# A change to a kernel

A Trainium2 kernel in Tile for eight cores. Each change is traced through the code before it is run; then its result is given, and at the end why.

## The kernel

This version passes the check below.

~~~python
import numpy as np
import ml_dtypes
import concourse.bass as bass
import concourse.tile as tile
from concourse import mybir
from concourse.libnrt import PhysicalAddress
from concourse.replica_groups import get_dma_mask_from_physical
from concourse.libnrt import logical_to_physical_core_id
F32 = mybir.dt.float32
BF16 = mybir.dt.bfloat16
ALU = mybir.AluOpType
ACTF = mybir.ActivationFunctionType
C_DECAY = 0.01 * 0.01
NH = 16
E = 8
def input_shard_spec():
    return {"L0_attn_x": (("core_a", "core_b"), None, None)}
def _tables():
    u = np.arange(256)
    c = C_DECAY
    pos = np.exp(c * u)
    neg = np.exp(-c * u)
    rows = np.concatenate([pos, neg])[None, :].astype(np.float32)
    scale = 1.0 / (np.sqrt(np.float32(128.0)) + 1e-8)
    p = np.arange(128)
    cst = np.zeros((128, 260), np.float32)
    for t in (0, 1):
        v = 128 * t + p
        f = pos if t == 0 else neg
        d = np.exp(-c * np.abs(v[:, None] - v[None, :]))
        cst[:, 128 * t:128 * t + 128] = d / (f[v][:, None] * f[v][None, :])
    for q in range(128):
        cst[q, 256 + (q % 32) // 8] = scale
    return rows, cst
def kernel(tc, ins, outs):
    nc = tc.nc
    out = outs[0]
    rows_np, cst_np = _tables()
    rows_d = nc.inline_tensor(rows_np)
    cst_d = nc.inline_tensor(cst_np)
    id_d = nc.inline_tensor(np.eye(128).astype(ml_dtypes.bfloat16))
    ET = mybir.EngineType
    with (
        tc.sbuf_pool(name="c", bufs=1) as cp,
        tc.sbuf_pool(name="w", bufs=2) as wp,
        tc.psum_pool(name="big", bufs=3) as pbig,
        tc.psum_pool(name="sm", bufs=2) as psm,
        tc.manual_schedule(engines={ET.PE, ET.DVE, ET.Activation, ET.Pool, ET.SP}),
    ):
        def S(shape, dt, name):
            return cp.tile(shape, dt, name=name)
        def PF(name):
            return psm.tile([128, 512], F32, name=name, tag="sm")
        def PB(name):
            return psm.tile([128, 512], BF16, name=name, tag="sm")
        V, A, G, T, Y = nc.vector, nc.scalar, nc.gpsimd, nc.tensor, nc.sync
        x_bf = S([128, 4, 128], BF16, "x_bf")
        dec = S([128, 512], F32, "dec")
        ident = S([128, 128], BF16, "ident")
        cst = S([128, 260], F32, "cst")
        diag = cst[:, 0:256]
        mask4 = cst[:, 256:260]
        wr = S([8, 128], BF16, "wr")
        W1T = [S([128, 1, 2048], BF16, "W1Ta"), S([128, 1, 2048], BF16, "W1Tb")]
        W2T = S([128, 4, 1024], BF16, "W2T")
        b1 = S([128, 128], BF16, "b1")
        wqkv = S([128, 4, 128], BF16, "wqkv")
        wd = S([128, 32], BF16, "wd")
        wu = S([32, 256], BF16, "wu")
        br = S([128, 8], BF16, "br")
        lnw = S([128, 128], BF16, "lnw")
        lnb = S([128, 128], BF16, "lnb")
        b2 = S([8, 128], BF16, "b2")
        zb = S([128, 512], BF16, "zb")
        ones = S([128, 128], BF16, "ones")
        mhalf = S([128, 4], F32, "mhalf")
        eps = S([128, 1], F32, "eps")
        junk = S([128, 1], F32, "junk")
        vA = S([128, 4, NH, 9], BF16, "vA")
        gat = [S([128, 8, 128], BF16, "gat0"), S([128, 8, 128], BF16, "gat1")]
        w1v = ins["L0_ffn_W1"].rearrange("e f h -> (e f) h")
        w2v = ins["L0_ffn_W2"].rearrange("e h f -> (e h) f")
        def row(nm, n):
            return ins[nm].rearrange("(o e) -> o e", o=1).to_broadcast([128, n])
        V.memset(eps[:], 1e-5)
        V.memset(zb[:], 0.0)
        Y.dma_start(out=x_bf[:], in_=ins["L0_attn_x"][0].rearrange("(a p) d -> p a d", p=128))
        Y.dma_start(out=W1T[0][:], in_=w1v[0:2048, :], transpose=True)
        A.dma_start(out=ident[:], in_=id_d[:, :])
        A.activation(junk[:], eps[:], ACTF.Sqrt)
        for g in range(4):
            G.dma_start(out=b1[32 * g:32 * g + 32, :], in_=ins["L0_ffn_b1"].rearrange("e (c f) -> (e c) f", f=128))
        G.dma_start(out=wr[:], in_=ins["L0_ffn_Wr"][:, :])
        for i in (1, 2):
            G.dma_start(out=wqkv[:, i, :], in_=ins["L0_attn_" + ("Wq", "Wk", "Wv")[i]][:, :])
        G.dma_start(out=wd[:], in_=ins["L0_attn_W_down_kv"][:, :])
        G.memset(ones[:], 1.0)
        G.memset(mhalf[:], -0.5)
        hv = V.snap(V.partition_id() % 2)
        ht = T.snap(T.partition_id() % 2)
        Y.dma_start(out=W1T[1][:], in_=w1v[2048:4096, :], transpose=True)
        Y.dma_start(out=W2T[:], in_=w2v[:, :], transpose=True)
        def own(hr, t):
            return x_bf[:, bass.ds(hr * 2 + t, 1), :]
        def oth(hr, t):
            return x_bf[:, bass.ds((1 - hr) * 2 + t, 1), :]
        wps = pbig.tile([128, 1024], F32, name="wps", tag="big")
        for i in range(6):
            T.matmul(wps[:, 0:512], zb[:, 0:128], zb[:], start=True, stop=True)
        st = S([128, 4, 6], F32, "st")
        mv = S([128, 4, 2], F32, "mv")
        ve = S([128, 4], F32, "ve")
        rstd = S([128, 4], F32, "rstd")
        xn = S([128, 4, 128], BF16, "xn")
        xnT = S([128, 512], BF16, "xnT")
        for t in range(2):
            V.bn_stats(st[:, t:t + 1, :], own(hv, t))
        for t in range(2):
            V.bn_aggr(mv[:, t, :], st[:, t, :])
        A.activation(ve[:, 0:2], mv[:, 0:2, 1], ACTF.Sqrt, bias=eps[:])
        V.reciprocal(rstd[:, 0:2], ve[:, 0:2])
        for t in range(2):
            V.tensor_scalar(xn[:, t:t + 1, :], own(hv, t), mv[:, t, 0:1], rstd[:, t:t + 1], ALU.subtract, ALU.mult)
        wrT = S([128, 8], BF16, "wrT")
        xT = S([128, 256], BF16, "xT")
        psx = PB("ps_x")
        T.transpose(psx[:, 256:264], wr[:], ident[0:8, 0:8])
        for t in range(2):
            T.transpose(psx[:, t * 128:(t + 1) * 128], own(ht, t), ident[:])
        gT = S([128, E, 4, 256], BF16, "gT")
        hps = {}
        def up_bias(e):
            for k in range(2):
                hps[e + k] = pbig.tile([128, 4, 256], F32, name="hp", tag="big")
                for m in range(2):
                    g = 32 * (2 * k + m)
                    r = g + (e + k) * 4 + 2 * m
                    T.matmul(hps[e + k][:, 2 * m:2 * m + 2, :], b1[g:g + 32, :], ident[g:g + 32, r:r + 2].unsqueeze(2).to_broadcast([32, 2, 256]), start=True, stop=False)
        def up_mm(e):
            for c in range(4):
                f0 = (e % 4) * 512 + c * 128
                T.matmul(hps[e][:, c, :], W1T[e // 4][:, 0, f0:f0 + 128], xnT[:, 0:256], start=False, stop=(c % 2 == 1))
        def gelu(e):
            A.activation(gT[:, e, :, :], hps[e][:], ACTF.Gelu)
        G.dma_start(out=wu[:, 0:128], in_=ins["L0_attn_W_up_k"][:, :])
        G.dma_start(out=wu[:, 128:256], in_=ins["L0_attn_W_up_v"][:, :])
        G.dma_start(out=br[:], in_=row("L0_ffn_br", 8))
        G.dma_start(out=wqkv[:, 0, :], in_=ins["L0_attn_Wq"][:, :])
        up_bias(0)
        psn = PB("ps_n")
        for t in range(2):
            T.transpose(psn[:, t * 128:(t + 1) * 128], xn[:, t, :], ident[:])
        V.tensor_copy(xnT[:, 0:256], psn[:, 0:256])
        up_mm(0)
        up_mm(1)
        gelu(0)
        gelu(1)
        V.tensor_copy(wrT[:], psx[:, 256:264])
        V.tensor_copy(xT[:], psx[:, 0:256])
        for t in range(2):
            V.bn_stats(st[:, 2 + t:3 + t, :], oth(hv, t))
        for t in range(2):
            V.bn_aggr(mv[:, 2 + t, :], st[:, 2 + t, :])
        V.tensor_scalar_add(ve[:, 2:4], mv[:, 2:4, 1], 1e-5)
        G.tensor_tensor(rstd[:, 2:4], ve[:, 2:4], mhalf[:, 0:2], ALU.pow)
        G.dma_start(out=dec[:], in_=rows_d[0:1, :].to_broadcast([128, 512]))
        G.dma_start(out=cst[:], in_=cst_d[:, :])
        G.memset(vA[:], 1.0)
        G.dma_start(out=b2[:], in_=ins["L0_ffn_b2"][:, :])
        G.dma_start(out=lnb[:], in_=row("L0_ffn_ln_b", 128))
        G.dma_start(out=lnw[:], in_=row("L0_ffn_ln_w", 128))
        G.dma_start(out=wqkv[:, 3, :], in_=ins["L0_attn_Wo"][:, :])
        hg = G.snap(G.partition_id() % 2)
        Sm = S([128, 8], F32, "Sm")
        lg = S([128, 2, 8], F32, "lg")
        lt = S([128, 2, 8], F32, "lt")
        mx = S([128, 2, 8], F32, "mx")
        dd = S([128, 2], F32, "dd")
        th = S([128, 2], F32, "th")
        w2 = S([128, 2], F32, "w2")
        cw = S([128, 8, 2], F32, "cw")
        cwb = S([128, 2, 8], BF16, "cwb")
        cwT = S([8, 256], BF16, "cwT")
        rps = PF("rps")
        T.matmul(rps[:, 0:8], ones[:], wrT[:], start=True, stop=True)
        for a in range(2):
            T.matmul(rps[:, 8 + a * 8:16 + a * 8], xT[:, a * 128:(a + 1) * 128], wrT[:], start=True, stop=True)
        sT = S([128, 128], BF16, "sT")
        aT = S([32, 128], BF16, "aT")
        mkv = S([128, 256], BF16, "mkv")
        pss = PF("ps_s")
        T.matmul(pss[:, 0:128], wqkv[:, 1, :], ident[:], start=True, stop=False)
        T.matmul(pss[:, 0:128], wqkv[:, 2, :], ident[:], start=False, stop=True)
        V.tensor_copy(Sm[:], rps[:, 0:8])
        V.tensor_copy(sT[:], pss[:, 0:128])
        for a in range(2):
            V.scalar_tensor_tensor(lt[:, a, :], Sm[:], mv[:, a, 0:1], rps[:, 8 + a * 8:16 + a * 8], ALU.mult, ALU.subtract, reverse1=True)
        up_bias(2)
        up_mm(2)
        psa = PF("ps_a")
        T.matmul(psa[0:32, 0:128], wd[:], sT[:], start=True, stop=True)
        V.tensor_copy(aT[:], psa[0:32, 0:128])
        for t in range(2):
            V.tensor_scalar(xn[:, 2 + t:3 + t, :], oth(hv, t), mv[:, 2 + t, 0:1], rstd[:, 2 + t:3 + t], ALU.subtract, ALU.mult)
        up_mm(3)
        gelu(2)
        gelu(3)
        psm_ = PF("ps_m")
        T.matmul(psm_[:, 0:256], aT[:], wu[:], start=True, stop=True)
        V.tensor_copy(mkv[:], psm_[:, 0:256])
        pst = PB("ps_t")
        for t in range(2):
            T.transpose(pst[:, t * 128:(t + 1) * 128], xn[:, 2 + t, :], ident[:])
        V.tensor_copy(xnT[:, 256:512], pst[:, 0:256])
        for a in range(2):
            V.scalar_tensor_tensor(lg[:, a, :], lt[:, a, :], rstd[:, a:a + 1], br[:], ALU.mult, ALU.add)
        for a in range(2):
            V.max(mx[:, a, :], lg[:, a, :])
        up_bias(4)
        up_mm(4)
        qsb = S([128, 2, 256], BF16, "qsb")
        qm = S([128, 2, 4, 256], BF16, "qm")
        qps = PF("qps")
        T.matmul(qps[:, 0:256], wqkv[:, 0, :], xnT[:, 0:256], start=True, stop=True)
        kT = S([128, 512], BF16, "kT")
        kps = PF("kps")
        T.matmul(kps[:], mkv[:, 0:128], xnT[:], start=True, stop=True)
        up_mm(5)
        gelu(4)
        gelu(5)
        dself = dec[:].rearrange("p (b u) -> p b u", b=4)[:, 0::3, :]
        V.tensor_tensor(qsb[:, 0, :].rearrange("p (b u) -> p b u", b=2), qps[:, 0:256].rearrange("p (b u) -> p b u", b=2), dself, ALU.mult)
        V.tensor_tensor(qsb[:, 1, :], qps[:, 0:256], dec[:, bass.ds(hv * 256, 256)], ALU.mult)
        V.tensor_tensor(kT[:, 0:256].rearrange("p (b u) -> p b u", b=2), kps[:, 0:256].rearrange("p (b u) -> p b u", b=2), dself, ALU.mult)
        V.scalar_tensor_tensor(kT[:, 256:512], kps[:, 256:512], float(np.exp(-C_DECAY * 256.0)), dec[:, bass.ds((1 - hv) * 256, 256)], ALU.mult, ALU.mult)
        V.tensor_sub(dd[:], mx[:, :, 0], mx[:, :, 1])
        vps = PF("vps")
        for t in range(4):
            T.matmul(vps[:, t * 128:(t + 1) * 128], xnT[:, t * 128:(t + 1) * 128], mkv[:, 128:256], start=True, stop=True)
        for j in range(4):
            V.tensor_scalar(qm[:, :, j, :], qsb[:], mask4[:, j:j + 1], None, ALU.mult)
        up_bias(6)
        up_mm(6)
        up_mm(7)
        gelu(6)
        A.activation(th[:], dd[:], ACTF.Tanh, scale=0.5)
        gelu(7)
        V.tensor_copy(vA[:, :, :, 0:8], vps[:].rearrange("p (t h d) -> p t h d", t=4, h=NH))
        V.tensor_scalar(w2[:], th[:], -0.5, 0.5, ALU.mult, ALU.add)
        for a in range(2):
            V.tensor_scalar(lt[:, a, :], lg[:, a, :], mx[:, a, 1:2], w2[:, a:a + 1], ALU.is_ge, ALU.mult)
            V.tensor_scalar(cw[:, :, a], lg[:, a, :], mx[:, a, 0:1], th[:, a:a + 1], ALU.is_ge, ALU.mult)
        V.tensor_add(cw[:], cw[:], lt[:].rearrange("p a e -> p e a"))
        V.tensor_copy(cwb[:], cw[:].rearrange("p e a -> p a e"))
        acc = S([128, 2, 128], F32, "acc")
        xnf = S([128, 2, 128], F32, "xnf")
        xlb = S([128, 2, 128], F32, "xlb")
        for a in range(2):
            G.tensor_scalar(xnf[:, a:a + 1, :], own(hg, a), mv[:, a, 0:1], rstd[:, a:a + 1], ALU.subtract, ALU.mult)
        for a in range(2):
            G.tensor_tensor(xlb[:, a:a + 1, :], own(hg, a), lnb[:].unsqueeze(1), ALU.add)
        for a in range(2):
            G.memset(gat[a][:], 0.0)
        base = S([128, 2, 128], F32, "base")
        fin = [S([128, 128], BF16, "fin0"), S([128, 128], BF16, "fin1")]
        oT = S([128, 2, 128], BF16, "oT")
        yps, tmps = {}, {}
        def moe_b2():
            psc = PB("ps_cw")
            for a in range(2):
                T.transpose(psc[0:8, a * 128:(a + 1) * 128], cwb[:, a, :], ident[:])
            V.tensor_copy(cwT[:], psc[0:8, 0:256])
            yp = PF("yb")
            for a in range(2):
                T.matmul(yp[:, a * 128:(a + 1) * 128], cwT[:, a * 128:(a + 1) * 128], b2[:], start=True, stop=True)
            V.tensor_add(acc[:], xnf[:], yp[:, 0:256].rearrange("p (a d) -> p a d", a=2))
        def moe_down(e):
            if e % 2 == 0:
                yps[e // 2] = psm.tile([128, 4, 128], F32, name="yp", tag="sm")
            yp = yps[e // 2]
            for a in range(2):
                for c in range(4):
                    T.matmul(yp[:, (e % 2) * 2 + a, :], gT[:, e, c, a * 128:(a + 1) * 128], W2T[:, c, e * 128:(e + 1) * 128], start=(c == 0), stop=(c == 3))
        def moe_add(k):
            tmp = wp.tile([128, 4, 128], F32, name="tmp", tag="tmp")
            V.tensor_tensor(tmp[:], yps[k][:], cw[:, 2 * k:2 * k + 2, :].rearrange("p e a -> p (e a)").unsqueeze(2).to_broadcast([128, 4, 128]), ALU.mult)
            for q in range(2):
                G.tensor_tensor(acc[:], acc[:], tmp[:, 2 * q:2 * q + 2, :], ALU.add)
        def moe_fin():
            st2 = S([128, 2, 6], F32, "st2")
            mv2 = S([128, 2, 2], F32, "mv2")
            ve2 = S([128, 2], F32, "ve2")
            rs2 = S([128, 2], F32, "rs2")
            for a in range(2):
                V.bn_stats(st2[:, a, :], acc[:, a, :])
            for a in range(2):
                V.bn_aggr(mv2[:, a, :], st2[:, a, :])
            V.tensor_scalar_add(ve2[:], mv2[:, :, 1], 1e-12)
            G.tensor_tensor(rs2[:], ve2[:], mhalf[:, 0:2], ALU.pow)
            V.scalar_tensor_tensor(base[:, 0, :], acc[:, 0, :], mv2[:, 0, 0:1], lnw[:], ALU.subtract, ALU.mult)
            V.scalar_tensor_tensor(base[:, 0, :], base[:, 0, :], rs2[:, 0:1], xlb[:, 0, :], ALU.mult, ALU.add)
            G.tensor_scalar(base[:, 1, :], acc[:, 1, :], mv2[:, 1, 0:1], rs2[:, 1:2], ALU.subtract, ALU.mult)
            G.tensor_tensor(base[:, 1, :], base[:, 1, :], lnw[:], ALU.mult)
            G.tensor_tensor(base[:, 1, :], base[:, 1, :], xlb[:, 1, :], ALU.add)
        tiles = []
        for a in range(2):
            n = [(a, 2, 0), (a, 2, 1), (a, 3, 0), (a, 3, 1), (a, 1 - a, 0), (a, 1 - a, 1)]
            d = [(a, a, 0), (a, a, 1)]
            tiles += [n[0], n[1], n[2], d[0], n[3], d[1], n[4], n[5]]
        NT = len(tiles)
        sps, exs, ops = {}, {}, {}
        def scores(i):
            a, kt, gp = tiles[i]
            var = 1 if kt >= 2 else 0
            sp = pbig.tile([128, 2, 4, 128], F32, name="sp", tag="big")
            sps[i] = sp
            for gg in range(2):
                g = gp * 2 + gg
                T.matmul(sp[:, gg, :, :], kT[32 * g:32 * g + 32, kt * 128:(kt + 1) * 128], qm[32 * g:32 * g + 32, var, :, a * 128:(a + 1) * 128], start=True, stop=True)
            if kt == a:
                V.tensor_tensor(sp[:].rearrange("p g j u -> p (g j) u"), sp[:].rearrange("p g j u -> p (g j) u"), diag[:, a * 128:(a + 1) * 128].unsqueeze(1).to_broadcast([128, 8, 128]), ALU.mult)
        def expo(i):
            ex = wp.tile([128, 8, 128], BF16, name="ex", tag="ex", bufs=4)
            exs[i] = ex
            A.activation(ex[:], sps[i][:].rearrange("p g j u -> p (g j) u"), ACTF.Exp)
        def av(i):
            a, kt, gp = tiles[i]
            if i % 8 == 0:
                ops[a] = PF("op")
            for hh in range(8):
                head = gp * 8 + hh
                T.matmul(ops[a][:, head * 9:head * 9 + 9], exs[i][:, hh, :], vA[:, kt, head, :], start=(i % 8 == 0 and hh == 0), stop=(i % 8 == 7 and hh == 7))
        rcs, ons = {}, {}
        def fin1(a):
            ov = ops[a][:, 0:144].rearrange("p (h d) -> p h d", d=9)
            rc = wp.tile([128, NH, 1], F32, name="rc", tag="rc")
            V.reciprocal(rc[:], ov[:, :, 8:9])
            on = wp.tile([128, NH, 8], BF16, name="on", tag="on")
            V.tensor_tensor(on[:], ov[:, :, 0:8], rc[:].to_broadcast([128, NH, 8]), ALU.mult)
            ons[a] = on
        def fin2(a):
            ps = PB("ps_ot")
            T.transpose(ps[:, 0:128], ons[a][:].rearrange("p h d -> p (h d)"), ident[:])
            V.tensor_copy(oT[:, a, :], ps[:, 0:128])
        def fin3(a):
            ps = PF("ps_f")
            T.matmul(ps[:, 0:128], oT[:, a, :], wqkv[:, 3, :], start=True, stop=True)
            V.tensor_add(fin[a][:], ps[:, 0:128], base[:, a, :])
        outv = out.rearrange("b s d -> (b s) d").rearrange("(r a p) d -> a p r d", r=8, p=128)
        def gather(cc, a):
            recv = cc.sems[a]
            for arm in tc.SwitchCoreId([ET.Pool]):
                rank = arm.logical % 8
                dst = arm.logical - rank
                me = arm.pa.phys
                dphys = logical_to_physical_core_id(dst, arm.node_id_4)
                dpa = PhysicalAddress.from_phys(dphys, node_id=arm.node_id_4)
                mask = get_dma_mask_from_physical(me, dphys)
                cc.remote_dma(gat[a][:, rank, :], fin[a][:], remote_sem=recv, pid=dpa.pnc, routing_id=dpa.rid, dma_engine_mask=mask)
                if rank == 0:
                    tot = 0
                    for r in range(8):
                        tot += bin(get_dma_mask_from_physical(logical_to_physical_core_id(dst + r, arm.node_id_4), dphys)).count("1")
                    cc.wait_inc(recv, tot, acquire=[gat[a][:]])
            Y.dma_start(out=outv[a], in_=gat[a][:])
        def warm(n):
            for _ in range(n):
                T.matmul(ops[1][:, 256:512], zb[:, 0:128], zb[:, 0:256], start=False, stop=False)
        with tc.collective(replica_groups=[list(range(8))], shared_outs=[gat[0][:], gat[1][:]], sems=2) as cc:
            extra = {
                0: [(moe_down, 2)],
                1: [(moe_down, 3), (moe_add, 1)],
                2: [(moe_down, 4)],
                3: [(moe_down, 5), (moe_add, 2)],
                4: [(moe_down, 6)],
                5: [(moe_down, 7), (moe_add, 3)],
                6: [(warm, 4), (fin2, 0)],
                7: [],
            }
            scores(0)
            scores(1)
            moe_b2()
            moe_down(0)
            moe_down(1)
            moe_add(0)
            expo(0)
            expo(1)
            for k in range(8):
                if k < 7:
                    scores(2 * k + 2)
                    scores(2 * k + 3)
                if k == 7:
                    fin3(0)
                    gather(cc, 0)
                av(2 * k)
                for f, arg in extra[k]:
                    f(arg)
                av(2 * k + 1)
                if k == 3:
                    fin1(0)
                if k == 5:
                    moe_fin()
                if k < 7:
                    expo(2 * k + 2)
                    expo(2 * k + 3)
            fin1(1)
            fin2(1)
            fin3(1)
            gather(cc, 1)
~~~

## The check

Each version is built for the chip and then run in the instruction-level simulator with its race detector on. The run must end, and the outputs must be finite and agree with the reference within bounds. A version can fail by a data race, a semaphore race, a deadlock, NaN or inf, wrong values, a read of memory that it has not written, or a refusal by the build. The simulator fills memory that was never written with NaN and refuses most reads of bytes that still belong to an earlier tile. Tile gives a tile its slot at its first write; tiles of one tag take their slots in the order in which the code first writes them, while other ready work may be reordered; a deadlock over slots is found when the kernel is built.

## Change 1, to the kernel above

~~~diff
--- before.py
+++ after.py
@@ -62,7 +62,7 @@
         mask4 = cst[:, 256:260]
         wr = S([8, 128], BF16, "wr")
         W1T = [S([128, 1, 2048], BF16, "W1Ta"), S([128, 1, 2048], BF16, "W1Tb")]
-        W2T = S([128, 4, 1024], BF16, "W2T")
+        W2T = [S([128, 4, 512], BF16, "W2Ta"), S([128, 4, 512], BF16, "W2Tb")]
         b1 = S([128, 128], BF16, "b1")
         wqkv = S([128, 4, 128], BF16, "wqkv")
         wd = S([128, 32], BF16, "wd")
@@ -88,25 +88,32 @@
         Y.dma_start(out=W1T[0][:], in_=w1v[0:2048, :], transpose=True)
         A.dma_start(out=ident[:], in_=id_d[:, :])
         A.activation(junk[:], eps[:], ACTF.Sqrt)
-        for g in range(4):
-            G.dma_start(out=b1[32 * g:32 * g + 32, :], in_=ins["L0_ffn_b1"].rearrange("e (c f) -> (e c) f", f=128))
+        A.dma_start(out=wqkv[:, 1, :], in_=ins["L0_attn_Wk"][:, :])
+        A.dma_start(out=wqkv[:, 2, :], in_=ins["L0_attn_Wv"][:, :])
+        A.dma_start(out=wqkv[:, 0, :], in_=ins["L0_attn_Wq"][:, :])
+        G.dma_start(out=b1[:].rearrange("(g r) f -> g r f", g=4), in_=ins["L0_ffn_b1"].rearrange("e (c f) -> (e c) f", f=128).unsqueeze(0).to_broadcast([4, 32, 128]))
         G.dma_start(out=wr[:], in_=ins["L0_ffn_Wr"][:, :])
-        for i in (1, 2):
-            G.dma_start(out=wqkv[:, i, :], in_=ins["L0_attn_" + ("Wq", "Wk", "Wv")[i]][:, :])
         G.dma_start(out=wd[:], in_=ins["L0_attn_W_down_kv"][:, :])
+        G.dma_start(out=wu[:, 0:128], in_=ins["L0_attn_W_up_k"][:, :])
+        G.dma_start(out=wu[:, 128:256], in_=ins["L0_attn_W_up_v"][:, :])
         G.memset(ones[:], 1.0)
         G.memset(mhalf[:], -0.5)
+        G.dma_start(out=br[:], in_=row("L0_ffn_br", 8))
+        G.dma_start(out=cst[:], in_=cst_d[:, :])
+        G.memset(vA[:], 1.0)
         hv = V.snap(V.partition_id() % 2)
-        ht = T.snap(T.partition_id() % 2)
+        Y.dma_start(out=dec[:], in_=rows_d[0:1, :].to_broadcast([128, 512]))
         Y.dma_start(out=W1T[1][:], in_=w1v[2048:4096, :], transpose=True)
-        Y.dma_start(out=W2T[:], in_=w2v[:, :], transpose=True)
+        Y.dma_start(out=W2T[0][:], in_=w2v[0:512, :], transpose=True)
+        Y.dma_start(out=W2T[1][:], in_=w2v[512:1024, :], transpose=True)
         def own(hr, t):
             return x_bf[:, bass.ds(hr * 2 + t, 1), :]
         def oth(hr, t):
             return x_bf[:, bass.ds((1 - hr) * 2 + t, 1), :]
         wps = pbig.tile([128, 1024], F32, name="wps", tag="big")
-        for i in range(6):
+        for i in range(9):
             T.matmul(wps[:, 0:512], zb[:, 0:128], zb[:], start=True, stop=True)
+        ht = T.snap(T.partition_id() % 2)
         st = S([128, 4, 6], F32, "st")
         mv = S([128, 4, 2], F32, "mv")
         ve = S([128, 4], F32, "ve")
@@ -121,56 +128,64 @@
         V.reciprocal(rstd[:, 0:2], ve[:, 0:2])
         for t in range(2):
             V.tensor_scalar(xn[:, t:t + 1, :], own(hv, t), mv[:, t, 0:1], rstd[:, t:t + 1], ALU.subtract, ALU.mult)
-        wrT = S([128, 8], BF16, "wrT")
-        xT = S([128, 256], BF16, "xT")
-        psx = PB("ps_x")
-        T.transpose(psx[:, 256:264], wr[:], ident[0:8, 0:8])
-        for t in range(2):
-            T.transpose(psx[:, t * 128:(t + 1) * 128], own(ht, t), ident[:])
         gT = S([128, E, 4, 256], BF16, "gT")
         hps = {}
-        def up_bias(e):
+        def up_tile(e):
+            hps[e] = pbig.tile([128, 4, 256], F32, name="hp", tag="big")
+        def up_bias(e, first):
             for k in range(2):
-                hps[e + k] = pbig.tile([128, 4, 256], F32, name="hp", tag="big")
                 for m in range(2):
                     g = 32 * (2 * k + m)
                     r = g + (e + k) * 4 + 2 * m
-                    T.matmul(hps[e + k][:, 2 * m:2 * m + 2, :], b1[g:g + 32, :], ident[g:g + 32, r:r + 2].unsqueeze(2).to_broadcast([32, 2, 256]), start=True, stop=False)
-        def up_mm(e):
+                    st_ = first or k == 1
+                    T.matmul(hps[e + k][:, 2 * m:2 * m + 2, :], b1[g:g + 32, :], ident[g:g + 32, r:r + 2].unsqueeze(2).to_broadcast([32, 2, 256]), start=st_, stop=not st_)
+        def up_mm(e, first):
             for c in range(4):
                 f0 = (e % 4) * 512 + c * 128
-                T.matmul(hps[e][:, c, :], W1T[e // 4][:, 0, f0:f0 + 128], xnT[:, 0:256], start=False, stop=(c % 2 == 1))
+                T.matmul(hps[e][:, c, :], W1T[e // 4][:, 0, f0:f0 + 128], xnT[:, 0:256], start=(first and c % 2 == 0), stop=(not first and c % 2 == 1))
         def gelu(e):
             A.activation(gT[:, e, :, :], hps[e][:], ACTF.Gelu)
-        G.dma_start(out=wu[:, 0:128], in_=ins["L0_attn_W_up_k"][:, :])
-        G.dma_start(out=wu[:, 128:256], in_=ins["L0_attn_W_up_v"][:, :])
-        G.dma_start(out=br[:], in_=row("L0_ffn_br", 8))
-        G.dma_start(out=wqkv[:, 0, :], in_=ins["L0_attn_Wq"][:, :])
-        up_bias(0)
+        up_tile(0)
+        up_tile(1)
+        up_bias(0, True)
         psn = PB("ps_n")
         for t in range(2):
             T.transpose(psn[:, t * 128:(t + 1) * 128], xn[:, t, :], ident[:])
         V.tensor_copy(xnT[:, 0:256], psn[:, 0:256])
-        up_mm(0)
-        up_mm(1)
+        up_mm(0, False)
+        up_mm(1, False)
         gelu(0)
         gelu(1)
-        V.tensor_copy(wrT[:], psx[:, 256:264])
-        V.tensor_copy(xT[:], psx[:, 0:256])
         for t in range(2):
             V.bn_stats(st[:, 2 + t:3 + t, :], oth(hv, t))
         for t in range(2):
             V.bn_aggr(mv[:, 2 + t, :], st[:, 2 + t, :])
         V.tensor_scalar_add(ve[:, 2:4], mv[:, 2:4, 1], 1e-5)
         G.tensor_tensor(rstd[:, 2:4], ve[:, 2:4], mhalf[:, 0:2], ALU.pow)
-        G.dma_start(out=dec[:], in_=rows_d[0:1, :].to_broadcast([128, 512]))
-        G.dma_start(out=cst[:], in_=cst_d[:, :])
-        G.memset(vA[:], 1.0)
         G.dma_start(out=b2[:], in_=ins["L0_ffn_b2"][:, :])
         G.dma_start(out=lnb[:], in_=row("L0_ffn_ln_b", 128))
         G.dma_start(out=lnw[:], in_=row("L0_ffn_ln_w", 128))
         G.dma_start(out=wqkv[:, 3, :], in_=ins["L0_attn_Wo"][:, :])
         hg = G.snap(G.partition_id() % 2)
+        wrT = S([128, 8], BF16, "wrT")
+        xT = S([128, 256], BF16, "xT")
+        psx = PB("ps_x")
+        T.transpose(psx[:, 256:264], wr[:], ident[0:8, 0:8])
+        for t in range(2):
+            T.transpose(psx[:, t * 128:(t + 1) * 128], own(ht, t), ident[:])
+        sT = S([128, 128], BF16, "sT")
+        aT = S([32, 128], BF16, "aT")
+        mkv = S([128, 256], BF16, "mkv")
+        pss = PF("ps_s")
+        T.matmul(pss[:, 0:128], wqkv[:, 1, :], ident[:], start=True, stop=False)
+        T.matmul(pss[:, 0:128], wqkv[:, 2, :], ident[:], start=False, stop=True)
+        V.tensor_copy(wrT[:], psx[:, 256:264])
+        V.tensor_copy(xT[:], psx[:, 0:256])
+        V.tensor_copy(sT[:], pss[:, 0:128])
+        up_tile(2)
+        up_mm(2, True)
+        for t in range(2):
+            V.tensor_scalar(xn[:, 2 + t:3 + t, :], oth(hv, t), mv[:, 2 + t, 0:1], rstd[:, 2 + t:3 + t], ALU.subtract, ALU.mult)
         Sm = S([128, 8], F32, "Sm")
         lg = S([128, 2, 8], F32, "lg")
         lt = S([128, 2, 8], F32, "lt")
@@ -181,43 +196,23 @@
         cw = S([128, 8, 2], F32, "cw")
         cwb = S([128, 2, 8], BF16, "cwb")
         cwT = S([8, 256], BF16, "cwT")
-        rps = PF("rps")
-        T.matmul(rps[:, 0:8], ones[:], wrT[:], start=True, stop=True)
-        for a in range(2):
-            T.matmul(rps[:, 8 + a * 8:16 + a * 8], xT[:, a * 128:(a + 1) * 128], wrT[:], start=True, stop=True)
-        sT = S([128, 128], BF16, "sT")
-        aT = S([32, 128], BF16, "aT")
-        mkv = S([128, 256], BF16, "mkv")
-        pss = PF("ps_s")
-        T.matmul(pss[:, 0:128], wqkv[:, 1, :], ident[:], start=True, stop=False)
-        T.matmul(pss[:, 0:128], wqkv[:, 2, :], ident[:], start=False, stop=True)
-        V.tensor_copy(Sm[:], rps[:, 0:8])
-        V.tensor_copy(sT[:], pss[:, 0:128])
-        for a in range(2):
-            V.scalar_tensor_tensor(lt[:, a, :], Sm[:], mv[:, a, 0:1], rps[:, 8 + a * 8:16 + a * 8], ALU.mult, ALU.subtract, reverse1=True)
-        up_bias(2)
-        up_mm(2)
+        up_tile(3)
+        up_bias(2, False)
         psa = PF("ps_a")
         T.matmul(psa[0:32, 0:128], wd[:], sT[:], start=True, stop=True)
         V.tensor_copy(aT[:], psa[0:32, 0:128])
-        for t in range(2):
-            V.tensor_scalar(xn[:, 2 + t:3 + t, :], oth(hv, t), mv[:, 2 + t, 0:1], rstd[:, 2 + t:3 + t], ALU.subtract, ALU.mult)
-        up_mm(3)
         gelu(2)
+        up_mm(3, False)
         gelu(3)
+        pst = PB("ps_t")
+        for t in range(2):
+            T.transpose(pst[:, t * 128:(t + 1) * 128], xn[:, 2 + t, :], ident[:])
+        V.tensor_copy(xnT[:, 256:512], pst[:, 0:256])
         psm_ = PF("ps_m")
         T.matmul(psm_[:, 0:256], aT[:], wu[:], start=True, stop=True)
         V.tensor_copy(mkv[:], psm_[:, 0:256])
-        pst = PB("ps_t")
-        for t in range(2):
-            T.transpose(pst[:, t * 128:(t + 1) * 128], xn[:, 2 + t, :], ident[:])
-        V.tensor_copy(xnT[:, 256:512], pst[:, 0:256])
-        for a in range(2):
-            V.scalar_tensor_tensor(lg[:, a, :], lt[:, a, :], rstd[:, a:a + 1], br[:], ALU.mult, ALU.add)
-        for a in range(2):
-            V.max(mx[:, a, :], lg[:, a, :])
-        up_bias(4)
-        up_mm(4)
+        up_tile(4)
+        up_mm(4, True)
         qsb = S([128, 2, 256], BF16, "qsb")
         qm = S([128, 2, 4, 256], BF16, "qm")
         qps = PF("qps")
@@ -225,33 +220,48 @@
         kT = S([128, 512], BF16, "kT")
         kps = PF("kps")
         T.matmul(kps[:], mkv[:, 0:128], xnT[:], start=True, stop=True)
-        up_mm(5)
-        gelu(4)
-        gelu(5)
         dself = dec[:].rearrange("p (b u) -> p b u", b=4)[:, 0::3, :]
         V.tensor_tensor(qsb[:, 0, :].rearrange("p (b u) -> p b u", b=2), qps[:, 0:256].rearrange("p (b u) -> p b u", b=2), dself, ALU.mult)
         V.tensor_tensor(qsb[:, 1, :], qps[:, 0:256], dec[:, bass.ds(hv * 256, 256)], ALU.mult)
         V.tensor_tensor(kT[:, 0:256].rearrange("p (b u) -> p b u", b=2), kps[:, 0:256].rearrange("p (b u) -> p b u", b=2), dself, ALU.mult)
         V.scalar_tensor_tensor(kT[:, 256:512], kps[:, 256:512], float(np.exp(-C_DECAY * 256.0)), dec[:, bass.ds((1 - hv) * 256, 256)], ALU.mult, ALU.mult)
+        up_tile(5)
+        up_bias(4, False)
+        gelu(4)
+        up_mm(5, False)
+        gelu(5)
+        rps = PF("rps")
+        T.matmul(rps[:, 0:8], ones[:], wrT[:], start=True, stop=True)
+        for a in range(2):
+            T.matmul(rps[:, 8 + a * 8:16 + a * 8], xT[:, a * 128:(a + 1) * 128], wrT[:], start=True, stop=True)
+        V.tensor_copy(Sm[:], rps[:, 0:8])
+        for a in range(2):
+            V.scalar_tensor_tensor(lt[:, a, :], Sm[:], mv[:, a, 0:1], rps[:, 8 + a * 8:16 + a * 8], ALU.mult, ALU.subtract, reverse1=True)
+        up_tile(6)
+        up_mm(6, True)
+        for j in range(4):
+            V.tensor_scalar(qm[:, :, j, :], qsb[:], mask4[:, j:j + 1], None, ALU.mult)
+        for a in range(2):
+            V.scalar_tensor_tensor(lg[:, a, :], lt[:, a, :], rstd[:, a:a + 1], br[:], ALU.mult, ALU.add)
+        for a in range(2):
+            V.max(mx[:, a, :], lg[:, a, :])
         V.tensor_sub(dd[:], mx[:, :, 0], mx[:, :, 1])
         vps = PF("vps")
         for t in range(4):
             T.matmul(vps[:, t * 128:(t + 1) * 128], xnT[:, t * 128:(t + 1) * 128], mkv[:, 128:256], start=True, stop=True)
-        for j in range(4):
-            V.tensor_scalar(qm[:, :, j, :], qsb[:], mask4[:, j:j + 1], None, ALU.mult)
-        up_bias(6)
-        up_mm(6)
-        up_mm(7)
+        up_tile(7)
+        up_bias(6, False)
         gelu(6)
+        up_mm(7, False)
         A.activation(th[:], dd[:], ACTF.Tanh, scale=0.5)
         gelu(7)
-        V.tensor_copy(vA[:, :, :, 0:8], vps[:].rearrange("p (t h d) -> p t h d", t=4, h=NH))
         V.tensor_scalar(w2[:], th[:], -0.5, 0.5, ALU.mult, ALU.add)
         for a in range(2):
             V.tensor_scalar(lt[:, a, :], lg[:, a, :], mx[:, a, 1:2], w2[:, a:a + 1], ALU.is_ge, ALU.mult)
             V.tensor_scalar(cw[:, :, a], lg[:, a, :], mx[:, a, 0:1], th[:, a:a + 1], ALU.is_ge, ALU.mult)
         V.tensor_add(cw[:], cw[:], lt[:].rearrange("p a e -> p e a"))
         V.tensor_copy(cwb[:], cw[:].rearrange("p e a -> p a e"))
+        V.tensor_copy(vA[:, :, :, 0:8], vps[:].rearrange("p (t h d) -> p t h d", t=4, h=NH))
         acc = S([128, 2, 128], F32, "acc")
         xnf = S([128, 2, 128], F32, "xnf")
         xlb = S([128, 2, 128], F32, "xlb")
@@ -273,19 +283,19 @@
             yp = PF("yb")
             for a in range(2):
                 T.matmul(yp[:, a * 128:(a + 1) * 128], cwT[:, a * 128:(a + 1) * 128], b2[:], start=True, stop=True)
-            V.tensor_add(acc[:], xnf[:], yp[:, 0:256].rearrange("p (a d) -> p a d", a=2))
+            V.tensor_add(acc[:], acc[:], yp[:, 0:256].rearrange("p (a d) -> p a d", a=2))
         def moe_down(e):
             if e % 2 == 0:
                 yps[e // 2] = psm.tile([128, 4, 128], F32, name="yp", tag="sm")
             yp = yps[e // 2]
             for a in range(2):
                 for c in range(4):
-                    T.matmul(yp[:, (e % 2) * 2 + a, :], gT[:, e, c, a * 128:(a + 1) * 128], W2T[:, c, e * 128:(e + 1) * 128], start=(c == 0), stop=(c == 3))
-        def moe_add(k):
+                    T.matmul(yp[:, (e % 2) * 2 + a, :], gT[:, e, c, a * 128:(a + 1) * 128], W2T[e // 4][:, c, (e % 4) * 128:(e % 4 + 1) * 128], start=(c == 0), stop=(c == 3))
+        def moe_add(k, first=False):
             tmp = wp.tile([128, 4, 128], F32, name="tmp", tag="tmp")
             V.tensor_tensor(tmp[:], yps[k][:], cw[:, 2 * k:2 * k + 2, :].rearrange("p e a -> p (e a)").unsqueeze(2).to_broadcast([128, 4, 128]), ALU.mult)
             for q in range(2):
-                G.tensor_tensor(acc[:], acc[:], tmp[:, 2 * q:2 * q + 2, :], ALU.add)
+                G.tensor_tensor(acc[:], xnf[:] if first and q == 0 else acc[:], tmp[:, 2 * q:2 * q + 2, :], ALU.add)
         def moe_fin():
             st2 = S([128, 2, 6], F32, "st2")
             mv2 = S([128, 2, 2], F32, "mv2")
@@ -306,7 +316,7 @@
         for a in range(2):
             n = [(a, 2, 0), (a, 2, 1), (a, 3, 0), (a, 3, 1), (a, 1 - a, 0), (a, 1 - a, 1)]
             d = [(a, a, 0), (a, a, 1)]
-            tiles += [n[0], n[1], n[2], d[0], n[3], d[1], n[4], n[5]]
+            tiles += [n[0], n[1], n[2], n[3], d[0], n[4], d[1], n[5]]
         NT = len(tiles)
         sps, exs, ops = {}, {}, {}
         def scores(i):
@@ -367,42 +377,50 @@
             for _ in range(n):
                 T.matmul(ops[1][:, 256:512], zb[:, 0:128], zb[:, 0:256], start=False, stop=False)
         with tc.collective(replica_groups=[list(range(8))], shared_outs=[gat[0][:], gat[1][:]], sems=2) as cc:
-            extra = {
-                0: [(moe_down, 2)],
-                1: [(moe_down, 3), (moe_add, 1)],
-                2: [(moe_down, 4)],
-                3: [(moe_down, 5), (moe_add, 2)],
-                4: [(moe_down, 6)],
-                5: [(moe_down, 7), (moe_add, 3)],
-                6: [(warm, 4), (fin2, 0)],
-                7: [],
-            }
             scores(0)
+            moe_down(0)
             scores(1)
-            moe_b2()
-            moe_down(0)
             moe_down(1)
-            moe_add(0)
+            scores(2)
+            moe_add(0, True)
+            moe_down(2)
+            moe_down(3)
+            moe_add(1)
             expo(0)
             expo(1)
-            for k in range(8):
-                if k < 7:
-                    scores(2 * k + 2)
-                    scores(2 * k + 3)
-                if k == 7:
-                    fin3(0)
-                    gather(cc, 0)
+            expo(2)
+            extra = [
+                [(moe_down, 4)],
+                [(moe_down, 5), (moe_add, 2)],
+                [(moe_down, 6)],
+                [(moe_down, 7), (moe_add, 3)],
+                [(warm, 4)],
+                [(warm, 4)],
+                [(warm, 2)],
+            ]
+            for k in range(7):
+                scores(2 * k + 3)
+                if k < 6:
+                    scores(2 * k + 4)
                 av(2 * k)
                 for f, arg in extra[k]:
                     f(arg)
                 av(2 * k + 1)
                 if k == 3:
                     fin1(0)
+                if k == 4:
+                    moe_b2()
+                    moe_fin()
                 if k == 5:
-                    moe_fin()
-                if k < 7:
-                    expo(2 * k + 2)
-                    expo(2 * k + 3)
+                    fin2(0)
+                if k == 6:
+                    fin3(0)
+                    gather(cc, 0)
+                expo(2 * k + 3)
+                if k < 6:
+                    expo(2 * k + 4)
+            av(14)
+            av(15)
             fin1(1)
             fin2(1)
             fin3(1)
~~~

### Trace

**1. Hunks, in order.**
- `W2T` becomes two [128,4,512] tiles, 8 KiB per partition in all, as before.
- Wk, Wv and Wq move to the ACT queue. Four `b1` loads become one Pool DMA through a `g r f` view. `wu`, `br`, `cst` and the `vA` memset come earlier. `dec` moves to SP. W2 is loaded by two transposes.
- Nine warm-up matmuls replace six, and `ht` is snapped after them.
- `up_tile` is split from `up_bias`, and `first` changes the start/stop flags.
- The `psx`, `pss`, `rps`, `psa`, `pst`, `psm_` and `vps` blocks are reordered (tag "sm", 2 slots of one bank).
- `moe_b2` adds onto `acc`, `moe_add(0, True)` seeds it from `xnf`, and `moe_down` indexes the split W2T.
- The tile order changes, and the main loop now runs 7 trips with scores three ahead (tag "big", 3 slots of two banks).

**2. W2 split.** `w2v` rows are (e h). Rows 0:512 hold experts 0..3 and rows 512:1024 hold 4..7. `W2T[e // 4][:, c, (e % 4) * 128:...]` gives e=0 tile 0 columns 0:128, e=5 tile 1 columns 128:256, e=7 tile 1 columns 384:512. Every transpose stays on SP, so there is one transposing stream.

**3. Moved loads: is a cast now on a hardware queue?** A cast would have to be issued from GpSimd. `x_bf`, also BF16, is already loaded by `Y.dma_start` from an input, and W1 goes through a two-byte transpose, so those inputs are bf16. The weights' dtype is not printed; nothing shows Wk differing from W1. `dec` is F32 from an F32 inline tensor, and `id_d` was already on ACT.

**4. The `b1` load.** `out=b1[:].rearrange("(g r) f -> g r f", g=4)` has dims [32 rows, 4], [1 row, 32], [1, 128]. The source has a zero step for g. Shapes match at [4,32,128], and read flat, partition 32g+r receives row r, as the four old DMAs gave. Is the destination legal? The Trainium skill's DMA page warns that an SBUF-side pattern whose non-leading dim steps whole partitions builds but mis-addresses on the chip, because the partition comes from dim 0 only. Here the destination's g and r are adjacent and collapse into one dim of 128 rows, though the source's pair does not. Whether the lowering collapses them is not printed. This stays open. If not collapsed, partitions other than 0, 32, 64 and 96 would be unwritten.

**5. Flags of the up projection.** `up_bias(0, True)` then `up_mm(0, False)` is the old scheme: bias starts, matmuls add.

For e=2, `up_mm(2, True)` gives c=0 start=True, which clears the whole 2 KiB bank's bits. c=1 has start=False on columns 256:512 of that bank, whose bits are clear, so it overwrites. c=2 and c=3 do the same in the next bank. Then `up_bias(2, False)`, k=0, has `st_` False: each bias matmul spans 512 columns with bits set and adds, stop=True. For k=1, `st_` is True, and `up_mm(3, False)` adds. The PSUM page's per-bank clearing gives the right sums. e=4/5 and 6/7 repeat it. Does gelu(2) run before its bias? It follows `up_bias(2, False)` in the code and reads the whole tile.

**6. "big" slots before the loop.** wps, hp0, hp1 fill three. hp2 waits for wps, whose matmuls are done; hp3 for gelu(0); hp4 for gelu(1); hp5 for gelu(2); hp6 for gelu(3); hp7 for gelu(4). Each gelu precedes the taker and depends on no later PE instruction: gelu(4) needs `up_bias(4, False)`, which writes hp5 after gelu(2) frees it. No cycle.

**7. "sm" slots before the loop.** psn, psx; pss after the `xnT` copy; psa after the `wrT`/`xT` copies; pst after `sT`; psm_ after `aT`; qps after the second `xnT` copy; kps after `mkv`; rps after both `qsb` writes; vps after the `kT` writes. The Vector order is wrT, xT, sT, xn, aT, xnT, mkv, qsb, kT, Sm. Each release comes before the Vector instruction that reads the next tile. `xn[2:4]` needs `rstd[:, 2:4]` from Pool, whose inputs `ve[:, 2:4]` and `mhalf` are earlier. Tanh sits between gelu(6) and gelu(7) and needs `dd`, from `rps`, before vps. Closed.

**8. Loop, "big" and "ex".** sp0, sp1, sp2 take the slots of gelu 5, 6, 7. At k=0, scores(3) and scores(4) need expo(0) and expo(1), already issued; then expo(3), expo(4). At k=1, scores(5) and (6) need expo(2) and (3). At k=3, scores(9) and (10) need expo(6) and (7). At k=6 only scores(15) runs, needing expo(12), and expo(15) follows. `ex` has 4 slots: expo(4) needs av(0), expo(6) needs av(2), both earlier on PE. All 16 tiles are scored, exponentiated and consumed, with av(14) and av(15) after the loop. Diagonals now sit at 4, 6, 12 and 14; `kt == a` still selects them, and each group keeps eight distinct pairs.

**9. Loop, "sm".** yps0 and yps1 follow rps and vps. op0 at av(0) needs a slot freed by moe_add(0). yps2 at moe_down(4) needs moe_add(1), issued before the loop. op0 lives to fin1(0) at k=3, so yps3 at k=2 must take yps2's slot, freed by moe_add(2) at k=1. The earlier order likewise cycled the yps tiles beside a live op0. op1 at k=4 takes yps3's slot after moe_add(3); psc takes op0's, then yb, then ps_ot at k=5 and ps_f at k=6. No tile needs a third slot at once.

**10. Does `warm` use `ops[1]` too early?** At k=4 `extra` runs after av(8), which creates op1 and clears the bank. Warm adds or writes zeros to columns 256:512, outside 0:144.

**11. The accumulator.** `moe_add(0, True)`: q=0 reads `xnf` and writes `acc`, q=1 adds. Pool wrote `xnf` before that. Adds 1..3 finish by k=3 and `moe_b2` adds at k=4 on Vector, ordered by tile dependencies. `moe_fin` follows, and `base` exists before fin3(0) at k=6. The sum is the same set of terms, reordered in fp32.

**12. Gather.** `gather(cc, 0)` follows fin3(0). No Pool compute is written after it except gather 1, so the Pool wait holds back nothing its peers need. The per-a semaphores are unchanged.

**13. Weighing.** No slot cycle, flag error or lost write was found. The riskiest new access is the `b1` destination; its flat addressing is right, and its collapsible leading pair favours the intended bytes, but the chip rule keeps doubt. Should it fail, unwritten `b1` rows would be met first by `up_bias(0, True)`, as an uninitialised read. The forecast is a pass.

Verdict before the run: it passes the check (chance of passing: 73 in 100).

### Result

The version read memory that it had not written, or went out of bounds.

~~~text
concourse.bass_interp.WorkerFailure: Worker process crashed during simulation: 1 (exit code 1), 2 (exit code 1), 3 (exit code 1), 4 (exit code 1), 5 (exit code 1), 6 (exit code 1), 7 (exit code 1), 8 (exit code 1)
Worker 1 raised ValueError: b1_120: access pattern [[4096, 4], [1, 4096]] at element offset 0, with 2-byte elements, spans bytes [0, 8192) of each partition, counted from the tensor's first byte there, but the tensor's bytes there are [0, 256). On trn2 a run past the end does not wrap into the next partition: it lands on whatever is allocated after the tensor in the same one. Keep the access inside the tensor, or allocate one tensor that covers the whole range
(The other workers' errors are in this exception's `raised`, and on stderr.)
~~~

## Trying a fix

Step 4 named this risk. In the `g r f` destination, r and f merged into `[1, 4096]`, leaving g as `[4096, 4]`. Thus 4096 two-byte elements span 8192 bytes of `b1`'s 256-byte row. Four copies, each with partitions in dim 0, supply the replicas.

~~~diff
--- before.py
+++ after.py
@@ -92,5 +92,6 @@
         A.dma_start(out=wqkv[:, 2, :], in_=ins["L0_attn_Wv"][:, :])
         A.dma_start(out=wqkv[:, 0, :], in_=ins["L0_attn_Wq"][:, :])
-        G.dma_start(out=b1[:].rearrange("(g r) f -> g r f", g=4), in_=ins["L0_ffn_b1"].rearrange("e (c f) -> (e c) f", f=128).unsqueeze(0).to_broadcast([4, 32, 128]))
+        for g in range(4):
+            G.dma_start(out=b1[32 * g:32 * g + 32, :], in_=ins["L0_ffn_b1"].rearrange("e (c f) -> (e c) f", f=128))
         G.dma_start(out=wr[:], in_=ins["L0_ffn_Wr"][:, :])
         G.dma_start(out=wd[:], in_=ins["L0_attn_W_down_kv"][:, :])
~~~

Each destination now has 32 partitions in dim 0 and 128 elements in its row, so it stays inside `b1` and all 128 rows are written. Three more Pool DMAs add no tile and no space. The crash may have hidden a fault in the new start flags, but recounting step 5 finds none. A pass is expected. Chance of passing: 85 in 100.

The patched version passed the check.

The run confirms that the four 32-partition copies cure the overrun and that the other hunks pass together beside them; it proves none of those hunks alone, and the patched version was not run on a chip. The patch gives up only the merging of the four `b1` loads into one. No other printed SBUF destination splits its partitions over two dims.

## Why change 1 failed

The deciding rule is in the Trainium skill's DMA page: an SBUF-side access pattern takes its partition from dim 0 only, and every later dim steps inside that partition's row. Before the change, each slice `b1[32 * g:32 * g + 32, :]` kept its partitions in dim 0, so no later dim could leave the row. A chip would be harmed too: the page says that such a pattern builds, runs and puts data in unrelated SBUF bytes, measured on trn2.

On a chip. This kernel on a chip: not run.

The trace in hindsight. Step 4 found the place, cited the right rule and then left it open. Its "read flat, partition 32g+r receives row r" is the reading which that rule denies. Its "Here the destination's g and r are adjacent and collapse into one dim of 128 rows" assumed a helpful merge, although the step itself noted that the source's pair does not collapse. The dims contiguous on both sides are r and f. Taking the view as written and comparing its later dims with one row of `b1` would have settled the forecast.

Step 13 then repeated the error in "its flat addressing is right" and weighed the "collapsible leading pair" as favouring a pass. It also placed the first failure at `up_bias(0, True)`; the DMA that loads `b1` was itself refused.

Step 12 gave a wrong reason with "the Pool wait holds back nothing its peers need": `cc.wait_inc` holds no engine by default; later accesses to the buffers in `acquire=` wait. The pass of the patched version agrees with the slot and flag conclusions of steps 5 to 11.

To carry over. When several DMAs into partition blocks are merged through a view such as `(g r) f -> g r f` on an SBUF tile, take only dim 0 as partitions and compare the bytes of the remaining dims with the tile's row. Do not count on the lowering to collapse the leading dims.
